# A change to a kernel

A Trainium2 kernel in raw Bass. Each change is traced through the code before it is run; then its result is given, and at the end why.

## The inputs

From the reference program:

~~~python
kernel_name = 'mk_flamingo_gated_d2_seqx_r8_eb2b2c'
~~~

The reference program's inputs, by name, type and shape:

~~~text
x: float32 [32, 128, 128]
ctx_1024: float32 [32, 77, 128]
mask_SxS2_bk1: bool [128, 77]
g_xattn: float32 [2]
g_ffn: float32 [2]
L0_xattn_w_q: float32 [128, 128]
L0_xattn_w_k: float32 [128, 128]
L0_xattn_w_v: float32 [128, 128]
L0_ffn_Wg: float32 [128, 8]
L0_ffn_W1: float32 [8, 128, 256]
L0_ffn_b1: float32 [8, 256]
L0_ffn_W2: float32 [8, 256, 128]
L0_ffn_b2: float32 [8, 128]
L1_xattn_wq: float32 [128, 128]
L1_xattn_bq: float32 [128]
L1_xattn_wk: float32 [128, 128]
L1_xattn_bk: float32 [128]
L1_xattn_wv: float32 [128, 128]
L1_xattn_bv: float32 [128]
L1_xattn_wo: float32 [128, 128]
L1_xattn_bo: float32 [128]
L1_ffn_W_gate_router: float32 [128, 8]
L1_ffn_expert_bias: float32 [8]
L1_ffn_Wg: float32 [8, 128, 96]
L1_ffn_Wu: float32 [8, 128, 96]
L1_ffn_Wd: float32 [8, 96, 128]
L1_ffn_Wg_s: float32 [128, 96]
L1_ffn_Wu_s: float32 [128, 96]
L1_ffn_Wd_s: float32 [96, 128]
~~~

## The kernel

This version passes the check below. Parts that the changes do not touch are left out, as marked.

~~~python
from contextlib import ExitStack
import concourse.bass as bass
from concourse import mybir
F32 = mybir.dt.float32
F32R = mybir.dt.float32r
BF16 = mybir.dt.bfloat16
F16 = mybir.dt.float16
U8 = mybir.dt.uint8
ALU = mybir.AluOpType
ACT = mybir.ActivationFunctionType
AX = mybir.AxisListType
P = 128
D = 128
NB = 32
TG = 4
NG = NB // TG
GT = TG * P
S2 = 77
SK = 78
GK = TG * SK
E = 8
HC = 2
F1 = 96
FC = 7
NH = 16
DH = 8
HQ = 4
NC4 = NH // HQ
LAG = 3
VW = 10
EPS = 1e-5
# ... lines 32 to 38 stand in the diff
    def at(self, n, k):
        return n * self.c + k if self.i is None else self.i * (2 * n) + (n * self.c + k)
    def pair(self, n, k):
        return n * (self.c // 2) + k if self.i is None else self.i * n + (n * (self.c // 2) + k)
    def tiles(self):
        return bass.ds(self.at(TG, 0), TG)
    def tile(self, t):
        return bass.ds(self.at(TG, t), 1)
    def cols(self, n):
        return bass.ds(self.at(n, 0), n)
def pipeline(eng, step, after_first=None):
    step(Group(None, 0), None, None)
    if after_first:
        after_first()
    step(Group(None, 1), Group(None, 0), None)
    with eng.Fori(0, (NG - 2) // 2) as i:
        step(Group(i, 2), Group(i, 1), Group(i, 0))
        step(Group(i, 3), Group(i, 2), Group(i, 1))
    step(None, Group(None, NG - 1), Group(None, NG - 2))
    step(None, None, Group(None, NG - 1))
class Link:
    def __init__(self, eng, sem, g, n):
        self.eng, self.sem, self.g, self.n, self.k = eng, sem, g, n, 0
    def __call__(self, ins, wait=None):
# ... lines 63 to 66 left out
            wait(self.eng, self.sem, self.g.at(self.n, self.k))
        else:
# ... lines 69 to 75 stand in the diff
    WCOL[_name] = (NW, NW + _w)
# ... lines 77 to 83 stand in the diff
    def sb(name, shape, dt=F32):
        return scope[0].enter_context(nc.sbuf_tensor(name, shape, dt))
# ... lines 86 to 89 left out
    def sem(name):
        return ctx.enter_context(nc.semaphore(name))
    with ctx:
        psum = ctx.enter_context(nc.psum_tensor("psum", [P, 8, 512], F32))
        bank = [psum[:, i, :] for i in range(8)]
# ... lines 95 to 97 left out
        logits = sb("logits", [P, NB, E])
        sc_h = sb("sc_h", [P, NB, E], F32R)
# ... lines 100 to 112 stand in the diff
        w_wk0 = sb("w_wk0", [P, P])
        w_m0 = sb("w_m0", [P, P])
        w_wv0 = sb("w_wv0", [P, P])
        b1s = sb("b1s", [P, E, HC])
        w_hi, w_lo = sb("w_hi", [P, NW], F32R), sb("w_lo", [P, NW], F32R)
# ... lines 118 to 120 left out
        (wg0h, wg0l), (wg1h, wg1l) = wpart("wg0"), wpart("wg1")
        (w1h, w1l), (w2h, w2l), (wqh, wql) = wpart("w1"), wpart("w2"), wpart("wq")
# ... lines 123 to 131 stand in the diff
        bo1 = sb("bo1", [1, P])
        bo_all = sb("bo_all", [1, P])
# ... lines 134 to 140 left out
        ctxg = sb("ctxg", [P, 2, GK])
# ... lines 142 to 157 left out
        s_split_hi = sem("weights_high_done")
        s_pool = sem("pool_chain")
# ... lines 160 to 166 stand in the diff
        s_out = [sem("out_stored0"), sem("out_stored1")]
        s_route = sem("routing_done")
        s_rchain = sem("routing_chain")
        s_re = sem("routing_exp")
        s_ract = sem("routing_act")
        first = [
# ... lines 173 to 179 stand in the diff
        block = ctx.enter_context(nc.Block())
        sp_parts, act_parts, dve_parts, pe_parts, pool_parts = [], [], [], [], []
        spare_v, spare_q = sb("spare_v", [1, 1]), sb("spare_q", [1, 1])
        def wait_apart(eng, s, value):
            eng.wait_ge(s, value)
            if isinstance(value, int):
                return
            if isinstance(eng, bass.BassVectorEngine):
                eng.memset(spare_v[:], 0.0)
            else:
                eng.tensor_tensor(spare_q[:], half_neg[0:1, 0:1], half_neg[0:1, 0:1], ALU.add)
        class LayerNorm:
            def __init__(self, name, t_bank, bufs, to_split=True, dst=None):
# ... lines 193 to 197 left out
                self.hi_done = sem(f"{name}_high_done")
                self.lo_done = sem(f"{name}_low_done")
# ... lines 200 to 212 left out
            def pool_rstd(self, q, g):
                _, m, ve, rs, _ = self.bufs
                p = g.parity
                wait_apart(q, self.stats_ready, g.at(1, 1))
                link = Link(q, self.pchain, g, 1)
                link(q.tensor_scalar(ve[:, p, :], m[:, p, :, 1], EPS, None, ALU.add))
                q.tensor_tensor(rs[:, p, :], ve[:, p, :], half_neg[:], ALU.pow).then_inc(self.rstd_ready, 1)
# ... lines 220 to 227 left out
            def pool_norm(self, q, g):
                _, m, _, rs, xo = self.bufs
                p = g.parity
                q.tensor_tensor(xo[:, p], x_all[:, g.tiles(), :],
                                m[:, p, :, 0:1].broadcast_to([P, TG, D]), ALU.subtract).then_inc(self.centred, 1)
                q.wait_ge(self.rstd_ready, g.at(1, 1))
                q.wait_ge(self.centred, g.at(1, 1))
                q.tensor_tensor(xo[:, p], xo[:, p], rs[:, p, :].unsqueeze(2).broadcast_to([P, TG, D]),
                                ALU.mult).then_inc(self.xn_ready, 1)
# ... lines 237 to 280 left out
        def product3(pe, o, wh, wl, h, l, start=True, stop=True):
            pe.matmul(o, wh, h, start=start, stop=False)
            pe.matmul(o, wh, l, start=False, stop=False)
            return pe.matmul(o, wl, h, start=False, stop=stop)
# ... lines 285 to 297 left out
        def dve_setup(v):
            v.memset(zero_col[:], 0.0).then_inc(s_dvec, 1)
        dve_parts.append(dve_setup)
        def act_setup(a):
# ... lines 302 to 304 left out
            a.activation(w_m0[:], bank[0][:, 0:P], ACT.Copy).then_inc(s_m0e, 1)
            a.wait_ge(s_dvec, 1)
        act_parts.append(act_setup)
        def pe_setup(pe):
            pe.wait_ge(s_first, 16 * len(first))
            pe.matmul(bank[0][:, 0:P], w_wk0[:], w_wq0[:], start=True, stop=True).then_inc(s_m0, 1)
            pe.wait_ge(s_m0e, 1)
        pe_parts.append(pe_setup)
        def dve_setup_late(v):
            k = [1]
            def link(ins):
# ... lines 316 to 322 stand in the diff
            v.tensor_copy(ident_bf[:], ident[:])
            link(v.tensor_copy(mask_f[:, 0:S2], mask_u8[:]))
            v.tensor_scalar(mask_bf[:], mask_f[:], MASK_FILL, None, ALU.mult)
            link(v.tensor_reduce(some_key[:], mask_f[:, 0:S2], AX.X, ALU.min))
            v.tensor_scalar(exp_scale[:], some_key[:], -float(DH) ** -0.5, float(DH) ** -0.5, ALU.mult,
                            ALU.add).then_inc(s_dve_setup, 1)
        def act_setup_late(a):
            a.wait_ge(s_m0, 2)
            a.activation(bo_all[:], M1[0:1, 0:P], ACT.Copy).then_inc(s_m0e, 1)
        def pe_setup_late(pe):
            pe.wait_ge(s_dve_setup, 1)
            pe.matmul(M1[0:1, 0:P], bv1[:], wo1[:], start=True, stop=False)
            pe.matmul(M1[0:1, 0:P], ones_row[:, 0:1], bo1[:], start=False, stop=True).then_inc(s_m0, 1)
            pe.wait_ge(s_m0e, 2)
        def act_split(a_, a):
            a_.wait_ge(s_dma[a.parity], a.pair(16, 16))
            a_.activation(w_hi[:, a.cols(WPIECE)], stage[:, a.parity, :], ACT.Copy).then_inc(s_split_hi, 1)
        def pool_split(q, a):
            q.wait_ge(s_split_hi, a.at(1, 1))
            cols = a.cols(WPIECE)
            q.tensor_tensor(w_lo[:, cols], stage[:, a.parity, :], w_hi[:, cols].bitcast(F32),
                            ALU.subtract).then_inc(s_split, 1)
# ... lines 345 to 348 left out
        with_a = dict(
# ... lines 350 to 352 left out
            pt=sb("a_pt", [S2, 2, GT]))
        A = with_a
        a_ctx = [sem("a_ctx_loaded0"), sem("a_ctx_loaded1")]
        a_k_ready, a_v_ready = sem("a_keys_ready"), sem("a_values_ready")
# ... lines 357 to 365 left out
        lg0 = RouterLogits("a_router", ln1, wg0h, wg0l, bank[7], bank[6])
# ... lines 367 to 382 left out
        def pool_a(q):
            def step(a, m, t):
                if t:
                    ln1.pool_rstd(q, t)
                if a:
                    ln0.pool_rstd(q, a)
                    pool_split(q, a)
            pipeline(q, step)
        pool_parts.append(pool_a)
        def pe_a(pe):
            def step(a, m, t):
# ... lines 394 to 445 left out
        def act_a(a_):
            def step(a, m, t):
# ... lines 448 to 453 left out
                if m:
                    p = m.parity
                    a_.wait_ge(a_sub, m.at(1, 1))
                    a_.activation(A["pr"][:, p, :, :], A["sm"][:, p, :, :], ACT.Exp,
                                  bias=zero_col[:, 0:1], scale=float(D) ** -0.5).then_inc(a_exp, 1)
# ... lines 459 to 472 left out
        def dve_a(v):
            route = Route(0, HEAD, route_buffers(stage[:].rearrange("p a c -> p (a c)")))
            def step(a, m, t):
# ... lines 476 to 531 left out
        class Route:
# ... lines 533 to 551 left out
            def act_sigmoid(self, a):
                a.activation(self.rt["wt"][:], logits[:, self.tiles, :], ACT.Exp, bias=zero_col[:, 0:1],
                             scale=-1.0).then_inc(s_re, 1)
# ... lines 555 to 578 left out
            def weights(self, v):
# ... lines 580 to 585 left out
                    link(v, v.tensor_tensor(r1["w2"], r1["e"], r1["w1"], ALU.mult))
# ... lines 587 to 608 left out
        B = dict(hr=sb("b_hr", [P, 2, HC, GT]), hs=sb("b_hs", [P, 2, HC, GT]),
# ... lines 610 to 630 left out
            def before(self, eng, s, g, k, back):
                if g.i is None and self.n * g.c + k - back < 0:
                    return
                eng.wait_ge(s, g.at(self.n, k - back + 1))
# ... lines 635 to 674 left out
        xb = ExpertPass("b", E, B["y"])
        Bb = B
        xb.high = lambda q: (Bb["hh"][:, q, :, :], Bb["hs"][:, q, :, :])
        xb.low = lambda q: (Bb["hl"][:, q, :, :], Bb["hs"][:, q, :, :], Bb["hh"][:, q, :, :].bitcast(F32))
# ... lines 679 to 681 left out
        c_prepare = {}
        def pe_b(pe):
# ... lines 684 to 711 left out
            def y_back(a, t):
                if a:
                    pe.wait_ge(xb.st_done, a.at(1, 1))
                elif not xb.first(t):
                    pe.wait_ge(ln2.lo_done, t.at(1, 0))
                xb.pe_y(pe, t, MISC)
            def step(a, m, t):
# ... lines 719 to 732 left out
                if not m:
# ... lines 734 to 744 stand in the diff
            tail = Route(0, TAIL, rt_tail)
            def relu(g, e):
# ... lines 747 to 751 left out
                ins.then_inc(xb.z_read, 1)
            def step(a, m, t):
# ... lines 754 to 765 left out
                else:
                    if a:
# ... lines 768 to 778 stand in the diff
            tail = Route(0, TAIL, rt_tail)
# ... lines 780 to 787 stand in the diff
                xb.before(v, xb.z_read, g, e, 0)
                xb.before(v, xb.bc_ready, g, e, 0)
                xb.before(v, xb.lo_done, g, e, 2)
                v.tensor_tensor(Bb["hs"][:, q, :, :], Bb["hr"][:, q, :, :],
                                SBC[q].unsqueeze(1).broadcast_to([P, HC, GT]), ALU.mult).then_inc(xb.scaled, 1)
            def low(g, k):
                xb.before(v, xb.used, g, k, 2)
                xb.dve_low(v, g, k)
            def step(a, m, t):
# ... lines 797 to 811 left out
                else:
                    if a:
# ... lines 814 to 874 stand in the diff
            if g.i is None and n * g.c + k - back < 0:
                return
            if wait:
                wait(eng, s, g.at(n, k - back + 1))
            else:
                eng.wait_ge(s, g.at(n, k - back + 1))
        def lagged(m, t, k):
            return (m, k) if k >= 0 else (t, NQ + k)
# ... lines 883 to 971 stand in the diff
                    ins = pe.transpose(M1[:, b * P:(b + 1) * P], on[:, b, :], ident[:])
# ... lines 973 to 981 left out
            def early(*units):
                for u in units:
                    if u == 0:
                        pe.wait_ge(xb.z_read, NG * E)
                    if u < NU:
                        prepare(Group(None, 0), u)
                    else:
                        prepare_values(Group(None, 0))
            if early_only:
# ... lines 991 to 1000 stand in the diff
                        transpose(g, q)
                    if m and i % 2 == 1 and i < NQ - 1:
# ... lines 1003 to 1057 stand in the diff
                        prepare_values(Group(None, 0))
# ... lines 1059 to 1085 stand in the diff
        act_parts.append(act_c)
# ... lines 1087 to 1103 stand in the diff
            def maximum(m, h):
                before(v, s1_ready, NHALF, m, h)
                s, mm = scores_of(h)
                v.tensor_reduce(mm, s, AX.X, ALU.max).then_inc(s1_max, 1)
            def shift(m, h):
                before(v, s1_exp, NHALF, m, h, 2)
                before(v, s1_max, NHALF, m, h)
# ... lines 1111 to 1131 stand in the diff
                xt = x_all[:, t.tiles(), :].rearrange("p b d -> p (b d)")
                v.scalar_tensor_tensor(out=xt, in0=M1, scalar=tg[:, 1:2], in1=xt,
                                       op0=ALU.mult, op1=ALU.add).then_inc(c_res, 1)
# ... lines 1135 to 1139 left out
                return early
            def step(a, m, t):
# ... lines 1142 to 1218 stand in the diff
        c_prepare["dve"] = lambda v, *units: dve_c(v, early_only=True)(*units)
        new_scope()
        B = dict(hr=sb("d_hr", [P, 2, HC, GT]), hs=sb("d_hs", [P, 2, 1, GT]),
# ... lines 1222 to 1226 left out
        xd.high = lambda q: (B["hh"][:, q, 0, :], B["hs"][:, q, 0, :])
        xd.low = lambda q: (B["hl"][:, q, 0, :], B["hs"][:, q, 0, :], B["hh"][:, q, 0, :].bitcast(F32))
        def gus(w, k, c):
            return w[:, (k * FC + c) * P:(k * FC + c + 1) * P]
        def pe_d(pe):
            pe.wait_ge(ln3.lo_done, NG)
# ... lines 1233 to 1253 left out
            def y_back(a, t):
                if a:
                    pe.wait_ge(xd.st_done, a.at(1, 1))
                elif not xd.first(t):
                    pe.wait_ge(xd.res, t.at(1, 0))
                xd.pe_y(pe, t, MISC)
            def step(a, m, t):
                for e in range(FC if m else LAG):
                    if m:
                        up(m, e)
                    g, k = xd.prev(m, t, e, LAG)
                    if g:
                        down(g, k)
                    if m and e == 2 and a:
                        place(a)
                    if m and e == 5 and t:
                        y_back(a, t)
                if not m:
                    if a:
                        place(a)
                    if t:
                        y_back(a, t)
            pipeline(pe, step)
        pe_parts.append(pe_d)
        def act_d(a_):
# ... lines 1279 to 1287 left out
            def step(a, m, t):
# ... lines 1289 to 1306 left out
        def dve_d(v):
# ... lines 1308 to 1320 left out
            def scale(g, e):
# ... lines 1322 to 1326 left out
            def low(g, k):
                xd.before(v, xd.used, g, k, 2)
                xd.dve_low(v, g, k)
            def step(a, m, t):
# ... lines 1331 to 1381 left out
def kernel(**inputs):
# ... lines 1383 to 1386 left out
    z = lambda *shape: np.zeros(shape, np.float32)
# ... lines 1388 to 1399 stand in the diff
        o[:w.shape[0]] = w
        return o.reshape(n, P, w.shape[1]).transpose(1, 0, 2).reshape(P, -1)
    def router(w):
        o = z(D, P)
        o[:, :E] = w
        return o
# ... lines 1406 to 1410 left out
    b2 = z(P, D)
    b2[0:E] = a["L0_ffn_b2"]
    b2[32:32 + E] = a["L0_ffn_b2"]
    part = {
# ... lines 1415 to 1421 stand in the diff
    }
    sel0, sel1 = z(P, E, P), z(P, FC, P)
    for e in range(E):
        sel0[[e, 32 + e], e, :] = 1.0
    for r in range(FC * P):
        e = r // F1
# ... lines 1428 to 1444 stand in the diff
    nc = bacc.Bacc("TRN2", target_bir_lowering=False, num_devices=1)
# ... lines 1446 to 1454 left out
~~~

## The check

Each version is built for the chip and then run in the instruction-level simulator with its race detector on. The run must end, and the outputs must be finite and agree with the reference within bounds. A version can fail by a data race, a semaphore race, a deadlock, NaN or inf, wrong values, a read of memory that it has not written, or a refusal by the build. The simulator fills memory that was never written with NaN and refuses most reads of bytes that still belong to an earlier tile.

## Change 1, to the kernel above

~~~diff
--- before.py
+++ after.py
@@ -32,7 +32,7 @@
 EPS_ROUTE = 1e-20
 MASK_FILL = -998244352.0
 TAKEN = -3.0e38
-HALF_RANGE = 10.397207708399179
+KS = 3 * HQ * DH
 class Group:
     def __init__(self, i, c):
         self.i, self.c, self.parity = i, c, c % 2
@@ -69,7 +69,7 @@
             self.eng.wait_ge(self.sem, self.g.at(self.n, self.k))
     def end(self):
         assert self.k == self.n, (self.k, self.n)
-WIDTH = dict(wg0=P, b2=P, sel0=E * P, w1=E * HC * P, w2=E * HC * P, wq=NC4 * P, wg1=P, sel1=FC * P,
+WIDTH = dict(wg0=P, b2=P, sel0=E * P, w1=E * HC * P, w2=E * HC * P, wq=P, wg1=P, sel1=FC * P,
              wgu=2 * FC * P, wd=FC * P)
 WCOL, NW = {}, 0
 for _name, _w in WIDTH.items():
@@ -77,7 +77,7 @@
     NW += _w
 WPIECE = NW // NG
 assert WPIECE * NG == NW and WCOL["wg0"][1] <= WPIECE
-def flamingo_kernel(nc, x, ctxT, mask, gates, ident_in, part_in, rank_in, weights, wq0, wk0, wv0T,
+def flamingo_kernel(nc, x, ctxT, mask, gates, ident_in, rank_in, weights, wq0, wk0, wv0T,
                     b1, bqs, wks, bks, wvT, bv, woT, bo, ebias, out):
     ctx = ExitStack()
     scope = [ctx]
@@ -100,13 +100,9 @@
         sc_l = sb("sc_l", [P, NB, E], F32R)
         ident = sb("ident", [P, P])
         ident_bf = sb("ident_bf", [P, P], BF16)
-        part = sb("part", [P, 2])
-        bqlo = sb("bqlo", [P, NC4])
-        bklo = sb("bklo", [P, NC4])
         rank = sb("rank", [P, E])
         gate_in = sb("gate_in", [P, 4])
         tg = sb("tg", [P, 4])
-        bias_hr = sb("bias_hr", [P, 1])
         zero_col = sb("zero_col", [P, 1])
         half_neg = sb("half_neg", [P, TG])
         w_wq0 = sb("w_wq0", [P, P])
@@ -123,9 +119,9 @@
         (wguh, wgul), (wdh, wdl), (b2h, b2l) = wpart("wgu"), wpart("wd"), wpart("b2")
         sel0 = wpart("sel0")[0].rearrange("p (e c) -> p e c", e=E)
         sel1 = wpart("sel1")[0].rearrange("p (e c) -> p e c", e=FC)
-        wk1 = sb("wk1", [P, NC4 * P])
-        bq1 = sb("bq1", [P, NC4])
-        bk1 = sb("bk1", [P, NC4])
+        wk1 = sb("wk1", [P, P])
+        bq1 = sb("bq1", [P, 1])
+        bk1 = sb("bk1", [P, 1])
         wv1 = sb("wv1", [P, P])
         bv1 = sb("bv1", [P, 1])
         wo1 = sb("wo1", [P, P])
@@ -160,7 +156,6 @@
         s_split = sem("weights_split")
         s_dvec = sem("dve_setup_chain")
         s_dve_setup = sem("dve_setup_done")
-        s_biases = sem("low_biases_done")
         s_tanh = sem("tanh_done")
         s_m0 = sem("m0_product")
         s_m0e = sem("m0_copied")
@@ -173,7 +168,7 @@
             (w_wq0[:], wq0), (w_wk0[:], wk0), (w_wv0[:], wv0T), (gate_in[:], gates), (ident[:], ident_in),
         ]
         small = [
-            (part[:], part_in), (rank[:], rank_in), (b1s[:], b1),
+            (rank[:], rank_in), (b1s[:], b1),
             (wk1[:], wks), (bq1[:], bqs), (bk1[:], bks), (wv1[:], wvT), (bv1[:], bv), (wo1[:], woT),
             (bo1[:], bo), (eb1[:], ebias), (mask_u8[:], mask),
         ]
@@ -316,7 +311,6 @@
                 k[0] += 1
                 ins.then_inc(s_dvec, 1)
                 v.wait_ge(s_dvec, k[0])
-            v.memset(bias_hr[:], HALF_RANGE)
             v.memset(mask_f[:, S2:SK], 0.0)
             link(v.memset(ones_row[:], 1.0))
             v.wait_ge(s_small, 16 * len(small))
@@ -734,11 +728,9 @@
                     if a:
                         place(a)
                     if t:
+                        y_back(a, t)
                         c_prepare["pe"](pe, 2)
-                        y_back(a, t)
-                        c_prepare["pe"](pe, 3, 4)
                         ln2.pe_transpose(pe, t)
-                        c_prepare["pe"](pe, 5, 6, 7, 8)
             pipeline(pe, step)
         pe_parts.append(pe_b)
         def act_b(a_):
@@ -768,11 +760,10 @@
                         xb.act_place(a_, a, MISC)
                     if t:
                         xb.act_high(a_, t, E - 1)
-                        c_prepare["act"](a_, 0, 1)
+                        c_prepare["act"](a_, 0)
                         xb.act_y(a_, t, Y)
-                        c_prepare["act"](a_, 2, 3, 4)
+                        c_prepare["act"](a_, 1, 2)
                         ln2.act_high(a_, t)
-                        c_prepare["act"](a_, 5, 6, 7, 8)
             pipeline(a_, step, lambda: tail.act_ratio(a_))
         act_parts.append(act_b)
         def dve_b(v):
@@ -780,8 +771,6 @@
             def route_last():
                 v.wait_ge(lg0.lg_copied, NG)
                 tail.all(v)
-                v.tensor_scalar(bqlo[:], bq1[:], part[:, 0:1], None, ALU.mult)
-                v.tensor_scalar(bklo[:], bk1[:], part[:, 1:2], None, ALU.mult).then_inc(s_biases, 1)
             v.wait_ge(s_pool, 2)
             def scale(g, e):
                 q = e % 2
@@ -814,61 +803,60 @@
                         xb.dve_place(v, a)
                     if t:
                         low(t, E - 1)
-                        c_prepare["dve"](v, 0, 1)
+                        c_prepare["dve"](v, 0)
                         xb.dve_residual(v, t, MISC)
                         ln2.dve_stats(v, t)
-                        c_prepare["dve"](v, 2)
+                        c_prepare["dve"](v, 1)
                         ln2.dve_norm(v, t)
-                        c_prepare["dve"](v, 3, 4)
                         ln2.dve_low(v, t)
-                        c_prepare["dve"](v, 5, 6, 7)
                         dve_setup_late(v)
             pipeline(v, step, route_last)
         dve_parts.append(dve_b)
         def pool_b(q):
             def step(a, m, t):
-                if t and not m:
-                    c_prepare["pool"](q)
                 if t:
                     ln2.pool_rstd(q, t)
-            pipeline(q, step)
+            pipeline(q, step, lambda: c_prepare["pool"](q))
         pool_parts.append(pool_b)
         new_scope()
-        NU = 2 * NC4
+        NU = 2
         NQ = TG * NC4
         NHALF = NQ // 2
-        w1_0, w1_1 = WCOL["w1"][0], WCOL["w2"][1]
-        qs = w_hi[:, w1_0:w1_1].rearrange("p (a c t) -> p a c t", a=2, c=NC4)
-        ks = w_lo[:, w1_0:w1_0 + 2 * NC4 * GK].rearrange("p (a c b k) -> p a c b k", a=2, c=NC4, b=TG)
-        kb = sb("c_kb", [P, 2, NC4, HQ, SK], F32R)
+        VC = DH + 1
+        w1_0 = WCOL["w1"][0]
+        s0, s1_ = WCOL["sel0"][0], WCOL["sel1"][0]
+        qhl = w_hi[:, s0:s0 + 2 * GT].rearrange("p (a t) -> p a t", a=2)
+        khl = w_lo[:, s1_:s1_ + 2 * GK].rearrange("p (a t) -> p a t", a=2)
+        qs = w_hi[:, w1_0:w1_0 + 2 * NC4 * GT].rearrange("p (a c t) -> p a c t", a=2, c=NC4)
+        q_dram = nc.dram_tensor("c_q_spread", [2, P, 2, GT], F32).ap()
+        k_dram = nc.dram_tensor("c_k_spread", [2, P, 2, GK], F32).ap()
         sm1 = sb("c_sm", [P, 2, 2 * HQ, S2])
         pf1 = sb("c_pf", [P, 2, 2 * HQ, S2])
-        ph = sb("c_ph", [S2, NC4, HQ * P], F16)
-        pl_ = sb("c_pl", [S2, NC4, HQ * P], F16)
-        pt32 = sb("c_pt32", [S2, 2, HQ * P])
+        pt = sb("c_pt", [S2, NC4, HQ * P])
+        o_t = sb("c_o_t", [P, NC4 * P])
         on = sb("c_on", [P, TG, D])
         ot = sb("c_ot", [P, GT])
-        o10 = sb("c_o10", [P, NH, VW])
         oi = sb("c_oi", [P, NH])
-        lowpart = sb("c_lowpart", [P, 2, GT], F32R)
-        v3 = sb("c_v3", [S2, 2, TG, NH, 3, VW], BF16)
-        vf = sb("c_vf", [S2, TG * D])
-        vr = sb("c_vr", [S2, TG * D])
         mx1 = sb("c_mx", [P, 2, 2 * HQ])
+        v4 = sb("c_v4", [S2, 2, TG, NH, VC])
+        kb0 = sb("c_kb0", [P, NC4, HQ, TG, SK], F32R)
+        kb1 = w_lo[:, s0:s0 + TG * NC4 * GK].rearrange("p (c j b k) -> p c j b k", c=NC4, j=HQ, b=TG)
+        kb = (kb0[:], kb1)
         c_ctx = [sem("c_ctx_loaded0"), sem("c_ctx_loaded1")]
-        u_ready, u_act, u_read = sem("c_prep_ready"), sem("c_prep_low"), sem("c_prep_read")
+        u_ready, u_act, u_read = sem("c_prep_ready"), sem("c_prep_high"), sem("c_prep_read")
         v_ready, v_copied = sem("c_values_ready"), sem("c_values_copied")
-        v_split, v_chain = sem("c_values_split"), sem("c_values_chain")
-        kb_zero, kb_placed = sem("c_keys_cleared"), [sem("c_keys_placed0"), sem("c_keys_placed1")]
+        k_spread = [sem("c_keys_spread0"), sem("c_keys_spread1")]
+        q_spread = [sem("c_queries_spread0"), sem("c_queries_spread1")]
+        qk_in = [sem("c_heads_placed0"), sem("c_heads_placed1")]
+        kb_zero, pv_zero = sem("c_keys_cleared"), sem("c_pv_cleared")
         s1_ready, s1_max, s1_sub, s1_exp = sem("c_scores"), sem("c_max"), sem("c_shifted"), sem("c_exp")
-        t1_ready, hi_done, pv_used = sem("c_probs_t"), sem("c_probs_high"), sem("c_pv")
-        lo_done = [sem("c_probs_low_even"), sem("c_probs_low_odd")]
-        o_read, o_inv, o_done = sem("c_out_summed"), sem("c_out_inverse"), sem("c_out_normed")
+        t1_ready, pt_done, pv_used = sem("c_probs_t"), sem("c_probs_copied"), sem("c_pv")
+        o_read, ob_ready, o_inv, o_done = sem("c_out_read"), sem("c_out_back"), sem("c_out_inverse"), sem("c_out_normed")
         ot_ready, ot_done = sem("c_out_transposed"), sem("c_out_t_copied")
         wo_ready, c_res = sem("c_projected"), sem("c_residual_done")
-        M1 = bank[6]
+        M1, PV, OB = bank[6], bank[4], bank[7]
         def prep_bank(a, u):
-            return bank[(0, 1)[u % 2] if a.i is None and a.c == 0 else (5, 7)[u % 2]]
+            return bank[(0, 1, 0)[u]] if a.i is None and a.c == 0 else bank[5]
         ln3 = LayerNorm("c_ln", M1, (stats, mv, vpe, rstd, xn))
         lg1 = RouterLogits("c_router", ln3, wg1h, wg1l, M1, M1)
         def before(eng, s, n, g, k, back=0, wait=None):
@@ -883,89 +871,109 @@
         def route_buffers_c():
             return route_buffers(sm1[:].rearrange("p a h k -> p (a h k)"), ctxg[:].rearrange("p a k -> p (a k)"))
         def sp_c(sp):
-            def place_keys(g, b):
-                for j in range(HQ):
-                    r = slice(4 * DH * j, 4 * DH * (j + 1))
-                    sp.dma_start(kb[r, b % 2, :, j, :].bitcast(F32),
-                                 ks[r, g.parity, :, b, :].bitcast(F32)).then_inc(kb_placed[b % 2], 16)
-            def step(a, m, t):
-                if m:
-                    for b in range(1, TG):
-                        before(sp, s1_ready, NHALF, m, 2 * b + 1, 4)
-                        place_keys(m, b)
+            def load_context(a):
+                if a.i is None and a.c < 2:
+                    sp.wait_ge(a_v_ready, NG)
+                before(sp, v_ready, 1, a, 0, 2)
+                sp.dma_start(ctxg[:, a.parity, :], ctxT[:, a.cols(GK)]).then_inc(c_ctx[a.parity], 16)
+            def spread_keys(a):
+                p = a.parity
+                before(sp, u_read, NU, a, 0)
+                sp.dma_start(k_dram[p], khl.bitcast(F32)).then_inc(k_spread[p], 16)
+            def place_keys(a, t):
+                p = a.parity
+                if a.i is None and a.c < 2:
+                    sp.wait_ge(kb_zero, a.c + 1)
+                if t:
+                    sp.wait_ge(s1_ready, t.at(NHALF, NHALF))
+                sp.wait_ge(k_spread[p], a.pair(16, 16))
+                for s, part in enumerate((0, 1, 0)):
+                    for j in range(HQ):
+                        r = 32 * s + DH * j
+                        src = k_dram[p, :, part, :].rearrange("(c j d) k -> j d c k", c=NC4, j=HQ)[j]
+                        sp.dma_start(kb[p][r:r + DH, :, j, :, :].rearrange("d c b k -> d c (b k)").bitcast(F32), src).then_inc(qk_in[p], 16)
+            def spread_queries(a):
+                p = a.parity
+                before(sp, u_read, NU, a, 1)
+                sp.dma_start(q_dram[p], qhl.bitcast(F32)).then_inc(q_spread[p], 16)
+            def place_queries(a):
+                p = a.parity
+                sp.wait_ge(q_spread[p], a.pair(16, 16))
+                if a.i is None and a.c == 0:
+                    sp.wait_ge(xb.used, NG * E)
+                for s, part in enumerate((0, 0, 1)):
+                    src = q_dram[p, :, part, :].rearrange("(c r) t -> r c t", c=NC4)
+                    sp.dma_start(qs[32 * s:32 * s + 32, p, :, :].bitcast(F32), src).then_inc(qk_in[p], 16)
+            def step(a, m, t):
                 if a:
-                    if m:
-                        before(sp, s1_sub, NHALF, m, 5)
-                    else:
-                        before(sp, u_read, NU, a, NU - 1)
-                    place_keys(a, 0)
-            sp.wait_ge(kb_zero, 2)
+                    load_context(a)
+                    spread_keys(a)
+                    place_keys(a, t)
+                    spread_queries(a)
+                    place_queries(a)
             pipeline(sp, step)
         sp_parts.append(sp_c)
         def pe_c(pe, early_only=False):
             def prepare(a, u):
-                p = a.parity
                 o = prep_bank(a, u)
                 if u == 0:
                     before(pe, v_copied, 1, a, 0, 1)
-                before(pe, u_read, NU, a, u, 2)
-                if u < NC4:
-                    w = slice(u * P, (u + 1) * P)
-                    ins = product3(pe, o.rearrange("p (a c) -> p a c", a=1), wqh[:, w], wql[:, w],
+                    pe.wait_ge(c_ctx[a.parity], a.pair(16, 16))
+                    ins = pe.matmul(o[:, 0:GK], wk1[:], ctxg[:, a.parity, :], start=True, stop=True)
+                else:
+                    if o is bank[5]:
+                        before(pe, u_read, NU, a, 0)
+                    ins = product3(pe, o.rearrange("p (a c) -> p a c", a=1), wqh, wql,
                                    xh[:, a.cols(1), :], xl[:, a.cols(1), :])
-                else:
-                    if u == NC4:
-                        pe.wait_ge(c_ctx[p], a.pair(16, 16))
-                    c = u - NC4
-                    ins = pe.matmul(o[:, 0:GK], wk1[:, c * P:(c + 1) * P], ctxg[:, p, :], start=True, stop=True)
                 ins.then_inc(u_ready, 1)
             def prepare_values(a):
-                before(pe, u_read, NU, a, NU - 2)
+                before(pe, u_read, NU, a, 0 if a.i is None and a.c == 0 else 1)
                 for b in range(TG):
-                    ins = pe.matmul(prep_bank(a, 0)[0:S2, b * D:(b + 1) * D], ctxg[:, a.parity, b * SK:b * SK + S2], wv1[:],
+                    ins = pe.matmul(prep_bank(a, 2)[0:S2, b * D:(b + 1) * D], ctxg[:, a.parity, b * SK:b * SK + S2], wv1[:],
                                     start=True, stop=True)
                 ins.then_inc(v_ready, 1)
             def scores(m, h):
                 b = h // 2
                 before(pe, s1_sub, NHALF, m, h, 1)
                 if h == 0:
-                    pe.wait_ge(u_read, m.at(NU, NU))
+                    pe.wait_ge(qk_in[m.parity], m.pair(240, 240))
                     if m.i is None and m.c == 0:
                         pe.wait_ge(v_copied, 1)
-                if h % 2 == 0:
-                    pe.wait_ge(kb_placed[b % 2], m.at(16 * HQ * TG // 2, 16 * HQ * (b // 2 + 1)))
                 for k in range(2):
                     c = (h % 2) * 2 + k
                     o = bank[k][:, 0:GK]
                     pe.matmul(o, ident_bf[:], mask_bf[:].unsqueeze(1).broadcast_to([P, HQ, SK]), start=True, stop=False)
-                    ins = pe.matmul(o, qs[:, m.parity, c, b * P:(b + 1) * P],
-                                    kb[:, b % 2, c, :, :].rearrange("p j k -> p (j k)"), start=False, stop=True)
+                    ins = pe.matmul(o, qs[0:KS, m.parity, c, b * P:(b + 1) * P],
+                                    kb[m.parity][0:KS, c, :, b, :], start=False, stop=True)
                 ins.then_inc(s1_ready, 1)
             def transpose(g, q):
                 h = q // 2
                 before(pe, s1_exp, NHALF, g, h)
-                if q % 2 == 0:
-                    before(pe, hi_done, NQ, g, q, 2)
-                else:
-                    before(pe, lo_done[1], NHALF, g, q // 2, 1)
+                before(pe, pt_done, NQ, g, q, 2)
                 for j in range(HQ):
                     ins = pe.transpose(bank[2 + q % 2][0:S2, j * P:(j + 1) * P],
                                        pf1[:, h % 2, (q % 2) * HQ + j, :], ident[:])
                 ins.then_inc(t1_ready, 1)
-            def values(g, q):
-                b, c = q // NC4, q % NC4
-                before(pe, lo_done[q % 2], NHALF, g, q // 2)
-                if c == 0:
+            def values(g, k):
+                b = k // 2
+                before(pe, pt_done, NQ, g, 2 * k + 1)
+                if k % 2 == 0:
                     before(pe, o_read, TG, g, b, 1)
                     if b == 0:
-                        pe.wait_ge(v_split, g.at(1, 1))
-                for j in range(HQ):
-                    h = c * HQ + j
-                    o = bank[4][:, h * 3 * VW:(h + 1) * 3 * VW]
-                    vv = v3[:, g.parity, b, h, :, :].rearrange("p s d -> p (s d)")
-                    pe.matmul(o, ph[:, q % NC4, j * P:(j + 1) * P], vv, start=True, stop=False)
-                    ins = pe.matmul(o, pl_[:, q % NC4, j * P:(j + 1) * P], vv, start=False, stop=True)
+                        pe.wait_ge(v_copied, g.at(1, 1))
+                        if g.i is None and g.c == 0:
+                            pe.wait_ge(pv_zero, 2)
+                for c in (2 * (k % 2), 2 * (k % 2) + 1):
+                    for j in range(HQ):
+                        ins = pe.matmul(PV[32 * j:32 * j + VC, c * P:(c + 1) * P], v4[:, g.parity, b, c * HQ + j, :],
+                                        pt[:, c, j * P:(j + 1) * P], start=True, stop=True)
                 ins.then_inc(pv_used, 1)
+            def out_back(g, b):
+                before(pe, o_read, TG, g, b)
+                before(pe, o_done, TG, g, b, 1)
+                for c in range(NC4):
+                    ins = pe.transpose(OB[:, c * P:(c + 1) * P], o_t[:, c * P:(c + 1) * P], ident[:])
+                ins.then_inc(ob_ready, 1)
             def turn_out(t):
                 pe.wait_ge(o_done, t.at(TG, TG))
                 for b in range(TG):
@@ -991,10 +999,13 @@
                 return early
             def step(a, m, t):
                 for i in range(NQ):
-                    g, q = lagged(m, t, i - 6)
-                    if g:
-                        values(g, q)
-                    if t and i == 6:
+                    g, q = lagged(m, t, i - 10)
+                    if g and q % NC4 == 0:
+                        out_back(g, q // NC4)
+                    g, q = lagged(m, t, i - 5)
+                    if g and q % 2 == 1:
+                        values(g, q // 2)
+                    if t and i == 8:
                         turn_out(t)
                     g, q = lagged(m, t, i - 3)
                     if g:
@@ -1003,55 +1014,45 @@
                         scores(m, (i + 1) // 2)
                     if a and i == NQ - 1:
                         scores(a, 0)
-                    if a and m and i < NU:
-                        prepare(a, i)
-                    if t and i == 6:
+                    if a and m and i in (0, 3):
+                        prepare(a, i // 3)
+                    if a and m and i == 6:
+                        prepare_values(a)
+                    if t and i == 9:
                         project(t)
-                    if a and m and i == NU:
-                        prepare_values(a)
-                    if t and i == 11:
+                    if t and i == 13:
                         ln3.pe_transpose(pe, t)
-                    if t and i == 13:
+                    if t and i == 14:
                         lg1.pe_product(pe, t)
-                    if t and i == 14:
+                    if t and i == 15:
                         lg1.pe_transpose(pe, t)
             pe.wait_ge(ln2.lo_done, NG)
             pe_setup_late(pe)
             pipeline(pe, step)
         pe_parts.append(pe_c)
         def act_c(a_, early_only=False):
-            def load_context(a):
-                if a.i is None and a.c < 2:
-                    a_.wait_ge(a_v_ready, NG)
-                before(a_, v_ready, 1, a, 0, 2)
-                a_.dma_start(ctxg[:, a.parity, :], ctxT[:, a.cols(GK)]).then_inc(c_ctx[a.parity], 16)
             def prepare(a, u):
-                k, c, w = (0, u, GT) if u < NC4 else (1, u - NC4, GK)
+                w = (GK, GT)[u]
                 before(a_, u_ready, NU, a, u)
-                blo = (bqlo, bklo)[k]
-                a_.activation(lowpart[:, u % 2, 0:w], prep_bank(a, u)[:, 0:w], ACT.Identity, bias=blo[:, c:c + 1],
-                              scale=part[:, k:k + 1]).then_inc(u_act, 1)
+                a_.activation((khl, qhl)[u][:, 0, :], prep_bank(a, u)[:, 0:w], ACT.Identity,
+                              bias=(bk1, bq1)[u][:, 0:1]).then_inc(u_act, 1)
             def prepare_values(a):
                 before(a_, v_ready, 1, a, 0)
-                before(a_, v_split, 1, a, 0, 1)
-                a_.activation(vf[:], prep_bank(a, 0)[0:S2, :], ACT.Copy).then_inc(v_copied, 1)
-            def high(g, q):
+                before(a_, pv_used, NHALF, a, NHALF - 1, 2 * NHALF)
+                a_.activation(v4[:, a.parity, :, :, 0:DH],
+                              prep_bank(a, 2)[0:S2, :].rearrange("p (b h d) -> p b h d", b=TG, h=NH),
+                              ACT.Copy).then_inc(v_copied, 1)
+            def copy(g, q):
                 before(a_, t1_ready, NQ, g, q)
-                before(a_, pv_used, NQ, g, q, NC4)
-                if q % 2 == 0:
-                    before(a_, lo_done[0], NHALF, g, q // 2, 2)
-                    a_.activation(pt32[:, q // 2 % 2, :], bank[2][0:S2, :], ACT.Copy)
-                a_.activation(ph[:, q % NC4, :], bank[2 + q % 2][0:S2, :], ACT.Copy).then_inc(hi_done, 1)
+                before(a_, pv_used, NHALF, g, q // 2, 2)
+                a_.activation(pt[:, q % NC4, :], bank[2 + q % 2][0:S2, :], ACT.Copy).then_inc(pt_done, 1)
             def exp(m, h):
                 before(a_, s1_sub, NHALF, m, h)
                 before(a_, t1_ready, NQ, m, 2 * h + 1, 4)
-                a_.activation(pf1[:, h % 2, :, :], sm1[:, h % 2, :, :], ACT.Exp, bias=bias_hr[:, 0:1],
+                a_.activation(pf1[:, h % 2, :, :], sm1[:, h % 2, :, :], ACT.Exp, bias=zero_col[:, 0:1],
                               scale=exp_scale[:, 0:1]).then_inc(s1_exp, 1)
             def early(*units):
                 for u in units:
-                    if u == 0:
-                        a_.wait_ge(s_biases, 1)
-                        load_context(Group(None, 0))
                     if u < NU:
                         prepare(Group(None, 0), u)
                     else:
@@ -1059,27 +1060,25 @@
             if early_only:
                 return early
             def step(a, m, t):
-                if a and m:
-                    load_context(a)
                 if t and not m:
                     a_.wait_ge(lg1.lg_copied, NG - 1)
                     Route(1, HEAD, route_buffers_c()).act_sigmoid(a_)
                 for i in range(NQ):
                     if m and i % 2 == 1:
                         exp(m, i // 2)
-                    if t and i == 6:
+                    if t and i == 8:
                         a_.wait_ge(ot_ready, t.at(1, 1))
                         a_.activation(ot[:], M1, ACT.Copy).then_inc(ot_done, 1)
                     g, q = lagged(m, t, i - 3)
                     if g:
-                        high(g, q)
-                    if a and m and i < NU:
-                        prepare(a, i)
-                    if a and m and i == NU:
+                        copy(g, q)
+                    if a and m and i in (1, 4):
+                        prepare(a, i // 3)
+                    if a and m and i == 7:
                         prepare_values(a)
-                    if t and i == 11:
+                    if t and i == 13:
                         ln3.act_high(a_, t)
-                    if t and i == 13:
+                    if t and i == 15:
                         lg1.act_copy(a_, t)
             act_setup_late(a_)
             pipeline(a_, step)
@@ -1087,17 +1086,11 @@
         def dve_c(v, early_only=False):
             route = Route(1, HEAD, route_buffers_c())
             def prepare(a, u):
-                p, o = a.parity, prep_bank(a, u)
-                lp = lowpart[:, u % 2, :].bitcast(F32)
+                w = (GK, GT)[u]
+                hl = (khl, qhl)[u]
                 before(v, u_act, NU, a, u)
-                if u < NC4:
-                    v.scalar_tensor_tensor(out=qs[:, p, u, :], in0=o, scalar=bq1[:, u:u + 1], in1=lp,
-                                           op0=ALU.add, op1=ALU.subtract).then_inc(u_read, 1)
-                else:
-                    c = u - NC4
-                    v.scalar_tensor_tensor(out=ks[:, p, c, :, :].rearrange("p b k -> p (b k)"), in0=o[:, 0:GK],
-                                           scalar=bk1[:, c:c + 1], in1=lp[:, 0:GK],
-                                           op0=ALU.add, op1=ALU.subtract).then_inc(u_read, 1)
+                v.scalar_tensor_tensor(out=hl[:, 1, :], in0=prep_bank(a, u)[:, 0:w], scalar=(bk1, bq1)[u][:, 0:1],
+                                       in1=hl[:, 0, :].bitcast(F32), op0=ALU.add, op1=ALU.subtract).then_inc(u_read, 1)
             def scores_of(h):
                 s = psum[:, 0:2, 0:GK].rearrange("p k (j s) -> p k j s", j=HQ)[:, :, :, 0:S2]
                 return s, mx1[:, h % 2, :].rearrange("p (k j) -> p k j", k=2)
@@ -1111,21 +1104,18 @@
                 s, mm = scores_of(h)
                 v.tensor_tensor(sm1[:, h % 2, :, :].rearrange("p (k j) s -> p k j s", k=2), s,
                                 mm.unsqueeze(3).broadcast_to([P, 2, HQ, S2]), ALU.subtract).then_inc(s1_sub, 1)
-            def low(g, q):
-                before(v, hi_done, NQ, g, q)
-                before(v, pv_used, NQ, g, q, NC4)
-                v.tensor_tensor(pl_[:, q % NC4, :], bank[2 + q % 2][0:S2, :], ph[:, q % NC4, :],
-                                ALU.subtract).then_inc(lo_done[1], 1)
-            def combine(g, b):
-                before(v, pv_used, NQ, g, NC4 * b + NC4 - 1)
-                v.tensor_reduce(o10[:], bank[4][:, 0:NH * 3 * VW].rearrange("p (h s d) -> p h d s", h=NH, s=3),
-                                AX.X, ALU.add).then_inc(o_read, 1)
+            def out_copy(g, b):
+                before(v, pv_used, NHALF, g, 2 * b + 1)
+                before(v, ob_ready, TG, g, b, 1)
+                v.tensor_copy(o_t[:], PV).then_inc(o_read, 1)
+            def back():
+                return OB.rearrange("p (h w) -> p h w", h=NH)
             def invert(g, b):
-                before(v, o_read, TG, g, b)
-                v.reciprocal(oi[:], o10[:, :, DH]).then_inc(o_inv, 1)
+                before(v, ob_ready, TG, g, b)
+                v.reciprocal(oi[:], back()[:, :, DH]).then_inc(o_inv, 1)
             def divide(g, b):
                 before(v, o_inv, TG, g, b)
-                v.tensor_tensor(on[:, b, :].rearrange("p (h d) -> p h d", h=NH), o10[:, :, 0:DH],
+                v.tensor_tensor(on[:, b, :].rearrange("p (h d) -> p h d", h=NH), back()[:, :, 0:DH],
                                 oi[:].unsqueeze(2).broadcast_to([P, NH, DH]), ALU.mult).then_inc(o_done, 1)
             def residual(t):
                 v.wait_ge(wo_ready, t.at(1, 1))
@@ -1142,77 +1132,47 @@
                 for i in range(NQ):
                     if m and i % 2 == 0:
                         maximum(m, i // 2)
-                    go, qo = lagged(m, t, i - 9)
-                    if go and qo % NC4 == 0:
-                        combine(go, qo // NC4)
-                    g, q = lagged(m, t, i - 4)
-                    if g and q % 2 == 1:
-                        low(g, q)
+                    go, qo = lagged(m, t, i - 11)
                     if go and qo % NC4 == 0:
                         invert(go, qo // NC4)
+                    g, q = lagged(m, t, i - 9)
+                    if g and q % NC4 == 0:
+                        out_copy(g, q // NC4)
                     if m and i % 2 == 0:
                         shift(m, i // 2)
-                    if a and m and 0 <= i - 1 < NU:
-                        prepare(a, i - 1)
                     if go and qo % NC4 == 0:
                         divide(go, qo // NC4)
-                    if t and i == 7:
+                    if a and m and i in (2, 5):
+                        prepare(a, i // 3)
+                    if t and i == 10:
                         residual(t)
                         ln3.dve_stats(v, t)
                         if not m:
                             route.first(v)
                             route.second(v)
-                    if t and i == 12:
+                    if t and i == 14:
                         ln3.dve_low(v, t)
                         if not m:
                             route.weights(v)
                     if t and i == 15:
                         lg1.dve_copy(v, t)
+            v.memset(PV, 0.0).then_inc(pv_zero, 1)
             pipeline(v, step)
         dve_parts.append(dve_c)
         def pool_c(q_):
-            q_.wait_ge(kb_zero, 3)
-            def heads(t):
-                return t[:].rearrange("p (b h d) -> p b h d", b=TG, h=NH)
-            def split_values(a, part):
-                def to(s):
-                    return v3[:, a.parity, :, :, s, 0:DH]
-                if part == 0:
-                    before(q_, v_copied, 1, a, 0)
-                    before(q_, pv_used, NQ, a, NQ - 1, 2 * NQ, wait_apart)
-                else:
-                    wait_apart(q_, v_chain, a.at(4, part))
-                ins = (lambda: q_.tensor_copy(to(0), heads(vf)),
-                       lambda: q_.tensor_tensor(heads(vr), heads(vf), to(0), ALU.subtract),
-                       lambda: q_.tensor_copy(to(1), heads(vr)),
-                       lambda: q_.tensor_tensor(heads(vf), heads(vr), to(1), ALU.subtract),
-                       lambda: q_.tensor_copy(to(2), heads(vf)))[part]()
-                ins.then_inc(v_chain if part < 4 else v_split, 1)
-            def low(g, q):
-                before(q_, pv_used, NQ, g, q, NC4)
-                before(q_, hi_done, NQ, g, q)
-                q_.tensor_tensor(pl_[:, q % NC4, :], pt32[:, q // 2 % 2, :], ph[:, q % NC4, :],
-                                 ALU.subtract).then_inc(lo_done[0], 1)
-            def step(a, m, t):
-                for i in range(NQ):
-                    g, q = lagged(m, t, i - 4)
-                    if g and q % 2 == 0:
-                        low(g, q)
-                    if t and i == 8:
-                        ln3.pool_rstd(q_, t)
-                        ln3.pool_norm(q_, t)
-                    if a and i in (9, 11, 13, 15):
-                        split_values(a, (i - 9) // 2)
-                    if m and i == 1:
-                        split_values(m, 4)
+            q_.wait_ge(xb.used, NG * E)
+            q_.memset(kb[1].bitcast(F32), 0.0).then_inc(kb_zero, 1)
+            def step(a, m, t):
+                if t:
+                    ln3.pool_rstd(q_, t)
+                    ln3.pool_norm(q_, t)
             pipeline(q_, step)
         pool_parts.append(pool_c)
         def pool_clear(q_):
-            q_.wait_ge(xb.lo_done, NG * E)
-            q_.memset(kb[:].bitcast(F32), 0.0).then_inc(kb_zero, 1)
-            q_.memset(v3[:], 0.0).then_inc(kb_zero, 1)
-            q_.wait_ge(kb_zero, 2)
-            q_.memset(v3[:, :, :, :, 0, DH:DH + 1], 1.0).then_inc(kb_zero, 1)
+            q_.wait_ge(s_route, 2)
+            q_.wait_ge(lg0.lg_copied, NG)
+            q_.memset(kb[0].bitcast(F32), 0.0).then_inc(kb_zero, 1)
+            q_.memset(v4[:, :, :, :, DH:VC], 1.0).then_inc(pv_zero, 1)
         c_prepare["pool"] = pool_clear
         c_prepare["pe"] = lambda pe, *units: pe_c(pe, early_only=True)(*units)
         c_prepare["act"] = lambda a, *units: act_c(a, early_only=True)(*units)
@@ -1388,12 +1348,6 @@
     ctxT = z(D, NB, SK)
     ctxT[:, :, :S2] = a["ctx_1024"].transpose(2, 0, 1)
     gates = np.broadcast_to(np.concatenate([a["g_xattn"], a["g_ffn"]])[None, :], (P, 4))
-    def stack(w):
-        o = np.zeros(w.shape[:-1] + (NC4, HQ, 4, DH), np.float32)
-        o[..., 0:3, :] = w.reshape(w.shape[:-1] + (NC4, HQ, 1, DH))
-        return o.reshape(w.shape[:-1] + (NC4 * P,))
-    def columns(v):
-        return stack(v).reshape(NC4, P).T
     def side_by_side(w):
         n = -(-w.shape[0] // P)
         o = z(n * P, w.shape[1])
@@ -1415,7 +1369,7 @@
         "wg0": router(a["L0_ffn_Wg"]), "b2": b2,
         "w1": a["L0_ffn_W1"].transpose(1, 0, 2).reshape(D, -1),
         "w2": side_by_side(a["L0_ffn_W2"].reshape(-1, D)),
-        "wq": stack(a["L1_xattn_wq"].T), "wg1": router(a["L1_ffn_W_gate_router"]),
+        "wq": a["L1_xattn_wq"].T, "wg1": router(a["L1_ffn_W_gate_router"]),
         "wgu": np.concatenate([hidden(a["L1_ffn_Wg"], a["L1_ffn_Wg_s"]),
                                hidden(a["L1_ffn_Wu"], a["L1_ffn_Wu_s"])], 1),
         "wd": side_by_side(np.concatenate([a["L1_ffn_Wd"].reshape(-1, D), a["L1_ffn_Wd_s"]])),
@@ -1428,17 +1382,13 @@
         if e <= E:
             sel1[[e, 32 + e], r // P, r % P] = 1.0
     part["sel0"], part["sel1"] = sel0.reshape(P, -1), sel1.reshape(P, -1)
-    lows = z(P, 2)
-    rows = np.arange(P) % (4 * DH) // DH
-    lows[rows == 2, 0] = 1.0
-    lows[rows == 1, 1] = 1.0
     rank = np.broadcast_to(np.arange(E, 0, -1).astype(np.float32)[None, :], (P, E))
     arrays = dict(
         x=a["x"], ctxT=ctxT.reshape(D, -1), mask=a["mask_SxS2_bk1"], gates=gates, ident_in=np.eye(P, dtype=np.float32),
-        part_in=lows, rank_in=rank, weights=np.concatenate([part[n] for n in WIDTH], 1),
+        rank_in=rank, weights=np.concatenate([part[n] for n in WIDTH], 1),
         wq0=a["L0_xattn_w_q"], wk0=a["L0_xattn_w_k"], wv0T=a["L0_xattn_w_v"].T,
         b1=a["L0_ffn_b1"].reshape(E, HC, P).transpose(2, 0, 1),
-        bqs=columns(a["L1_xattn_bq"]), wks=stack(a["L1_xattn_wk"].T), bks=columns(a["L1_xattn_bk"]),
+        bqs=a["L1_xattn_bq"][:, None], wks=a["L1_xattn_wk"].T, bks=a["L1_xattn_bk"][:, None],
         wvT=a["L1_xattn_wv"].T, bv=a["L1_xattn_bv"][:, None],
         woT=a["L1_xattn_wo"].T, bo=a["L1_xattn_bo"][None, :],
         ebias=np.broadcast_to(a["L1_ffn_expert_bias"][None, :], (P, E)))
~~~

### Trace

1. Hunks in order.
- `HALF_RANGE` goes and `KS = 96` comes. `wq` shrinks to 128 columns. The `part` input and `part`, `bqlo`, `bklo`, `bias_hr`, `s_biases` go. `wk1`, `bq1`, `bk1` shrink.
- Phase B tail: the early units shrink from nine to three (K, Q, V). ACT and DVE calls follow. `pool_clear` moves to just after the first B step.
- Phase C buffers: `qhl`, `khl`, `qs`, `kb1` live in `w_hi`/`w_lo`; `kb0`, `pt`, `o_t`, `v4` are new, as are DRAM `q_dram`, `k_dram`. Banks: PV=4, prep=5, M1=6, OB=7.
- SP loads context and spreads and places heads. PE, ACT, DVE and Pool loops have new lags.
- Host side: plain weights in place of stacked ones.

2. Weight columns. 128+128+1024+2048+2048+128+128+896+1792+896 = 9216, and 9216/8 = 1152, so the assert holds. Offsets: sel0 256, w1 1280, w2 3328, wq 5376, sel1 5632, wgu 6528. `qhl` is w_hi 256..1280, exactly sel0. `qs` is w_hi 1280..5376, exactly w1 and w2. `khl` is w_lo 5632..6256, inside sel1's low half, where only `wpart("sel1")[0]` is used. `kb1` is w_lo 256..5248, short of wq. b2 at 128..256 is untouched, and wq, wg1, wgu and wd survive.

3. Space. New C scope: sm 4928, pf 4928, pt 8192, o_t 2048, on 2048, ot 2048, oi 64, mx 64, v4 4608, kb0 19968 = 48896 bytes. The old C scope summed to 52864. The persistent buffers shrink too. Stage falls to 2304 floats; the phase C routing buffers fit in 1232+624 floats, so the same layout fits.

4. Removed names. Is `bias_hr`, `part` or `s_biases` still read? `exp` now uses `zero_col`, set in `dve_setup`, and ACT waited on `s_dvec` in `act_setup`. The exponent shift existed for F16 probabilities, which are now fp32, and it cancels in the ratio.

5. Early units. ACT and DVE run 0, then 1; ACT then runs V. PE's call with 2 is printed; the call for 0 and 1 sits in lines left out, which the diff does not change. Unit 0 needs `c_ctx[0]`, issued by SP after `a_v_ready >= 8`, so no cycle. Unit 0 is in bank 0 behind `z_read`; V reuses bank 0 after `u_read >= 1`. ACT writes `qhl` over sel0 after `act_y`, by which time the B placements and broadcasts have fed everything. PE V precedes `ln2.pe_transpose`, ACT V precedes `ln2.act_high`, and DVE unit 1 precedes `dve_norm`: the orders agree.

6. Head layout. Channel = 32c+8j+d. `k_dram` as `(c j d) k -> j d c k` at j gives [8,4,312], and the destination `d c (b k)` is [8,4,312]. K strips are high, low, high; Q strips are high, high, low. The 96-row product gives hh + lh + hl. Other heads' rows need zeros in kb: `kb_zero >= 1` guards kb[0], and `>= 2` guards kb[1].

7. DMA counts. 12 key DMAs and 3 query DMAs give 15*16 = 240, and `pair(240, 240)` gives 240 for groups 0 and 1, 480 for 2 and 3. Only the full count is waited on. Could group 2's key spread overwrite `k_dram[0]` while group 0's placement reads it? It waits `u_read >= 5`, which follows PE's prepare of group 2, which follows `scores(0,0)` and its qk_in wait. Closed. Could ACT overwrite `khl` for group a+1 while the spread DMA of a reads it? PE issued `scores(a,0)` at i=15 of the earlier step after qk_in(a), which SP issues only after `k_spread`. Closed, and likewise for `qhl`.

8. kb[p] and qs[p] reuse: `s1_ready >= t.at(8,8)` covers a-2. kb[1] is cleared by Pool after `xb.used >= 64`; qs waits for the same count. ctxg[p] waits `v_ready >= a-1`, so V of a-2 is finished.

9. Steady step (a,m,t). PE K prepare i=0, ACT 1, DVE 2; PE Q i=3 waits `u_read`; ACT 4, DVE 5; PE V i=6; ACT 7. Bank 5 is free for the next K by `v_copied`. ACT's V write waits `pv_used` for group a-2, complete at PE i=4.

10. Output chain for t: transpose q15 at i=2, copy i=2, `values(7)` i=4, `out_copy(3)` i=5, `out_back(3)` i=6, invert and divide i=7, `turn_out` i=8, ot copy 8, project 9, residual 10, transpose 13, `dve_low` 14, product 14. For m: values 0 and 1 at PE i=6 and 8, `out_copy(0)` at 9; then at PE i=10 come `out_back(0)` and `values(2)`, which waits `o_read`. Each wait points to an equal or earlier index issued before it. No cycle. In the last step t=7 has no m, and the lagged indices still serve t.

11. pt slots: `copy(q)` waits `pv_used` for q//2-2; with four slots, q-4 belongs to that pair. `transpose` waits `pt_done` of q-2 for its bank. M1: turn_out for the next t follows `o_done`, which DVE issues after `dve_copy` of the earlier group.

12. PV. Matmuls write partitions 32j..32j+8 only, and `out_copy` reads 128. DVE's `v.memset(PV, 0.0)` precedes; PE waits `pv_zero >= 2` (DVE one, Pool one). The Trainium skill's PSUM page says that `first_mm` clears bits and not data, so the zeros stay and the transposes see finite rows. Starts 0/32/64/96 are legal column tiles. In OB, column 32h+8 is the sum from the v4 ones column. `divide` has one PSUM tensor input and one SBUF.

13. Scope reuse. `pool_clear` writes kb0 and the ones of v4 after `s_route >= 2` and `lg_copied >= 8`, while B still runs; formerly it waited `xb.lo_done`. Do those bytes belong to B's buffers? v4 begins at 24320 and kb0 at 28928 of the C scope. The printed b_hr and b_hs take 8192 each, ending at 16384 if placed first. The places of hh, hl and y are in lines left out, as is `new_scope`. If hh and hl follow in the same scope they would reach 32768, and the memset would race with them. The new order puts all late buffers first and the two early-written ones last, and the route wait fits an overlap with the tail routing buffers only. This stays open; the printed lines show no overlap.

14. Host arrays: `wks` [128,128], `bqs` [128,1] match the tiles, and `rank_in` order matches the signature.

15. Forecast. Queue orders, counts, banks and layouts close. The riskiest new access is the early memset of kb0 and v4 during B; its guard is `q_.wait_ge(s_route, 2)` with `lg0.lg_copied`, enough if B's live buffers end below 24320. A pass is the likelier result; failing that, a data race there.

Verdict before the run: it passes the check (chance of passing: 66 in 100).

### Result

The version failed with a data race.

~~~text
RaceCondition: Single-core race (core 0)
WRITE(b_hl) without proper synchronization with prior op WRITE(c_v4) which is Pool instruction #61, but this WRITE is only synchronized with Pool instructions through #59.
Prior Instruction I-378 :  PL Memset out=[dt.float32@c_v4_set+8:[[1152, 77], [9, 128]]] mode=Const constant=1065353216  update:S[c_pv_cleared]++1
Current Instruction I-2123 : DVE TensorTensor wait:S[b_hidden_high]>=1 out=[dt.float32r@b_hl_set:[[2048, 128], [1, 1024]]] in=[dt.float32@b_hs_set:[[2048, 128], [1, 1024]], dt.float32@b_hh_set:[[2048, 128], [1, 1024]]] op=AluOpType.subtract  update:S[b_hidden_low]++1
~~~

## Trying a fix

Step 13 named this overlap and left it open. Pool's ones memset of `c_v4` is the prior write, DVE's `b_hl` write the current one; the `s_route` and `lg0.lg_copied` waits release Pool too early. The kb0 memset has the same slip. Both need the end of phase B.

~~~diff
--- before.py
+++ after.py
@@ -817,5 +817,6 @@
                 if t:
                     ln2.pool_rstd(q, t)
-            pipeline(q, step, lambda: c_prepare["pool"](q))
+            pipeline(q, step)
+            c_prepare["pool"](q)
         pool_parts.append(pool_b)
         new_scope()
@@ -1170,6 +1171,5 @@
         pool_parts.append(pool_c)
         def pool_clear(q_):
-            q_.wait_ge(s_route, 2)
-            q_.wait_ge(lg0.lg_copied, NG)
+            q_.wait_ge(ln2.lo_done, NG)
             q_.memset(kb[0].bitcast(F32), 0.0).then_inc(kb_zero, 1)
             q_.memset(v4[:, :, :, :, DH:VC], 1.0).then_inc(pv_zero, 1)
~~~

`ln2.lo_done >= NG` follows the last residual and the last projection reads, so all of B's buffers are idle. Pool issues its last `ln2.pool_rstd` before the wait, and the early units need no cleared keys, so no cycle forms; SP merely holds at `kb_zero`. The remaining risk is a second fault in the new phase C that this race hid, such as a wait among the ACT value writes, the spreads or the PSUM banks. Chance of passing: 72 in 100.

The patched version passed the check.

The run confirms that the wait on `ln2.lo_done` closes the reported race; the patched version was not run on a chip. It adds more order than needed for `b_hl`: `xb.used >= NG * E`, the wait `pool_c` already has, would do, so "Both need the end of phase B" claims more than the report shows; whether the `kb0` bytes need the later wait is not decided by the printed lines. The early clearing under phase B is given up. For `kb0` the overlap, and "all of B's buffers are idle", rest on left-out lines; no run tested either hunk alone.

## Why change 1 failed

The rule, from the message and the code: accesses by different engines to shared bytes, at least one of them a write, need a semaphore order. Before the change `q_.wait_ge(xb.lo_done, NG * E)`, issued under `if t and not m`, gave it. On a chip, later B writes would destroy the ones from which `values` makes the denominator that `invert` reads, since ACT rewrites only `0:DH`; the memset could also put 1.0 into live B data.

The trace in hindsight. Step 13 reached the right place and dropped it: "This stays open; the printed lines show no overlap". It had already computed that hh and hl "would reach 32768" against `v4` at 24320, then let an assumed deliberate design ("the route wait fits an overlap with the tail routing buffers only") settle the matter.

Printed code was enough to refuse a pass on this point, though the buffers' order is in lines left out. `xb.low` indexes `hl` and `hh` just as it does `hs`, so four such buffers, likely of 8192 bytes each, serve B's loop. The waits on `s_route` and `lg0.lg_copied` that took the place of the removed one do not order the memset after B's last `b_hl` write, and the ones must last from the memset into phase C. Step 15 then forecast a pass on the unproved condition.

Step 3's sums are right: the old C scope totals 52864 bytes and the new one 48896. A total that fits says nothing about which bytes two scopes share.

To carry over. When a write to a later scope's buffer is moved earlier, or its wait on the previous phase is removed or weakened, add up both scopes' byte offsets, and require either disjoint bytes or a wait for the last user of each overlapped buffer.
